# A change to a kernel

A Trainium2 kernel in raw Bass. Each change is traced through the code before it is run; then its result is given, and at the end why.

## The inputs

From the reference program:

~~~python
kernel_name = 'mk_conv_attn_hybrid_d2_conv_nhwc512_r4_d98976'
~~~

The reference program's inputs, by name, type and shape:

~~~text
x: float32 [16, 32, 32, 128]
L0_conv_qkv_w: float32 [384, 128]
L0_conv_q_bias: float32 [128]
L0_conv_v_bias: float32 [128]
L0_conv_logit_scale: float32 [16, 1, 1]
L0_conv_cpb_w1: float32 [128, 2]
L0_conv_cpb_b1: float32 [128]
L0_conv_cpb_w2: float32 [16, 128]
L0_conv_proj_w: float32 [128, 128]
L0_conv_proj_b: float32 [128]
L0_conv_norm1_g: float32 [128]
L0_conv_norm1_b: float32 [128]
L0_conv_fc1_w: float32 [512, 128]
L0_conv_fc1_b: float32 [512]
L0_conv_fc2_w: float32 [128, 512]
L0_conv_fc2_b: float32 [128]
L0_conv_norm2_g: float32 [128]
L0_conv_norm2_b: float32 [128]
L1_attn_Wqkv: float32 [128, 384]
L1_attn_Wout: float32 [128, 128]
L1_attn_bout: float32 [128]
L1_attn_conv_w: float32 [33, 1, 2, 16]
L1_ffn_gate_w: float32 [8, 128]
L1_ffn_gate_b: float32 [8]
L1_ffn_sw1: float32 [2, 512, 128]
L1_ffn_sb1: float32 [2, 512]
L1_ffn_sw2: float32 [2, 128, 512]
L1_ffn_sb2: float32 [2, 128]
L1_ffn_rw1: float32 [8, 512, 128]
L1_ffn_rb1: float32 [8, 512]
L1_ffn_rw2: float32 [8, 128, 512]
L1_ffn_rb2: float32 [8, 128]
~~~

## The kernel

This version passes the check below. Parts that the changes do not touch are left out, as marked.

~~~python
from contextlib import ExitStack
import math
import numpy as np
import concourse.bass as bass
from concourse import mybir
F32 = mybir.dt.float32
F16 = mybir.dt.float16
ALU = mybir.AluOpType
ACT = mybir.ActivationFunctionType
X = mybir.AxisListType.X
C = 128
P = 128
# ... lines 13 to 16 left out
NP = T // P
NH, HD = 16, 8
AH, AD = 8, 16
LM = 64
# ... lines 21 to 24 left out
FC = F // P
# ... lines 26 to 28 left out
TG = 512
NR = 2 * 16 * T // TG + NE - 1
RJ = 33
class Signal:
    def __init__(self, sem, per, by=1):
        self.sem, self.per, self.by = sem, per, by
    def at(self, turn, n):
        return turn * (self.per * self.by) + n * self.by
# ... lines 37 to 66 left out
def build(nc, NB, A, out):
    _, _, _, KY, KX = window_constants()
    with ExitStack() as ctx:
# ... lines 70 to 85 left out
        def apart(eng):
            eng.sem_inc(s_apart, 1)
# ... lines 88 to 112 left out
        xs = nc.dram_tensor("xs_dram", [(NE * RJ + 1) * TG, 2 * C], F16).ap()
# ... lines 114 to 117 left out
        def phase_setup(c1, W):
            with ExitStack() as c2:
# ... lines 120 to 170 left out
                with nc.Block() as block:
# ... lines 172 to 198 left out
                    def _(ac):
# ... lines 200 to 209 left out
                        ac.activation(wvc[:], bank(3)[:, 0:C], ACT.Copy).then_inc(s_ac, 1)
# ... lines 211 to 217 left out
                    def _(ve):
# ... lines 219 to 230 left out
                        for dst, src, at, w in ((qb2, qb, 0, 2 * C), (pb2, projb, 2 * C, C), (fb2, f2b, 3 * C, C)):
                            ve.tensor_copy(b16[:, at:at + w], src[0:64, :]).then_inc(s_ve, 1)
# ... lines 233 to 235 left out
                            ve.tensor_tensor(dst[32:33, :], src[32:33, :], b16[32:33, at:at + w], ALU.subtract).then_inc(s_ve, 1)
# ... lines 237 to 273 left out
        def phase_attention(c1, W):
# ... lines 275 to 291 left out
            on = sb("on", [P, 2, C])
# ... lines 293 to 321 left out
                def real(self):
                    return not isinstance(self.b, int) or 0 <= self.b < NB
# ... lines 324 to 329 left out
            def met(eng, s, q, n=1):
                if q.real():
                    eng.wait_ge(s.sem, (s.per * s.by) * NP * q.b + s.by * (s.per * q.p + n))
# ... lines 333 to 357 left out
            with nc.Block() as block:
# ... lines 359 to 405 left out
                def _(ac):
# ... lines 407 to 415 left out
                    def masked(q, g):
                        if q.real():
                            ac.activation(qm[:, q.u % 2, :, g % 2, :, g // 2, :],
                                          bank(4)[:, 0:2 * P].rearrange("p (a w t) -> p a w t", a=2, w=2), ACT.Copy, scale=msk[:, g:g + 1]).then_inc(qm_ok.sem, 1)
                    def beat(s):
# ... lines 421 to 429 left out
                        else:
                            q = s + 5
                            if q.real():
                                unit(ac, xT_ps, q)
                                met(ac, v_ps, q - 3)
                                ac.activation(xT[:, q.u % 2], bank(5)[:, 0:2 * P].rearrange("p (a t) -> p a t", t=N).unsqueeze(2)
                                              .to_broadcast([P, 4, 2, N]), ACT.Copy).then_inc(xT_ok.sem, 1)
                        q = s - 2
                        if q.real():
                            met(ac, onT_ps, q)
                            met(ac, pj_ps, q - 2)
                            ac.activation(onT[:, q.odd, :], bank(6)[:, 0:P], ACT.Copy).then_inc(onT_ok.sem, 1)
# ... lines 442 to 453 left out
                        if q.real():
                            met(ac, mT_ps, q)
                            met(ac, t_ps, q - 2)
                            ac.activation(mT[:, q.odd, :], bank(5)[:, 0:64].bitcast(F16), ACT.Copy).then_inc(mT_ok.sem, 1)
# ... lines 458 to 542 left out
                def _(pe):
                    high = lambda a: a.bitcast(BF16).rearrange("p (n two) -> p n two", two=2)[:, :, 1]
                    def rows(j):
                        return slice(32 * j, 32 * j + 32)
                    def half(w):
                        return slice(64 * w, 64 * w + 64)
# ... lines 549 to 661 left out
        def phase_mlp(W):
            TURNS = NB // 2
            assert NB % 2 == 0
            with ExitStack() as c1:
# ... lines 666 to 682 left out
                class Group:
# ... lines 684 to 686 left out
                    def real(self):
                        return not isinstance(self.g, int) or 0 <= self.g < TURNS
# ... lines 689 to 695 left out
                def met(eng, s, q, n=1):
                    if q.real():
                        eng.wait_ge(s.sem, (s.per * s.by * 4) * q.g + s.by * (s.per * q.k + n))
# ... lines 699 to 703 left out
                def groups(eng, body):
                    for k in range(-1, 4 * min(2, TURNS - 1)):
                        body(Group(0, k))
                    if TURNS > 3:
                        with eng.Fori(2, TURNS - 1) as g:
                            for k in range(4):
                                body(Group(g, k))
                    for k in range(4):
                        body(Group(TURNS - 1, k))
                    body(Group(TURNS, 0))
                with nc.Block() as block:
                    @block.sync
                    def _(sp):
                        def load(q):
                            if q.real():
                                p = q - 4
                                if p.real():
                                    sp.wait_ge(stored[p.k].sem, 16 * (p.g + 1))
                                    apart(sp)
                                sp.dma_start(xm[:, q.k], q.rows(x1d)).then_inc(x_in[q.k].sem, 16)
                        load(Group(0, 0))
                        def group(s):
                            load(s + 2)
                            q = s - 1
                            if q.real():
                                met(sp, x_ok, q, 4)
                                apart(sp)
                                sp.dma_start(q.rows(mid), xm[:, q.k]).then_inc(stored[q.k].sem, 16)
                        groups(sp, group)
                        for k in range(4):
                            sp.wait_ge(stored[k].sem, 16 * TURNS)
                    @block.gpsimd
                    def _(gp):
                        def group(s):
                            if s.real():
                                landed(gp, s)
                                met(gp, tr_ps, s)
                                apart(gp)
# ... lines 742 to 744 left out
                            if q.real():
                                met(gp, mv_ok, q, 4)
                                apart(gp)
                                gp.tensor_tensor(rstd[:], mv[:, :, 1], eps[:, 0:4], ALU.add).then_inc(ve_ok.sem, 1)
                                met(gp, ve_ok, q)
                                apart(gp)
# ... lines 751 to 753 left out
                    def _(ac):
                        def group(s):
                            for f in range(FC):
# ... lines 757 to 762 left out
                                if f == 1 and q.real():
                                    met(ac, tr_ps, q)
                                    met(ac, h_ps, q - 2, 4)
                                    ac.activation(xh[:, q.r, :], bank(q.r), ACT.Copy).then_inc(hi_ok.sem, 1)
                        groups(ac, group)
                    @block.vector
                    def _(ve):
                        def group(s):
# ... lines 771 to 774 left out
                            def tile_spread(t):
                                met(ve, st_ok, q, t + 1)
                                apart(ve)
# ... lines 778 to 806 left out
                    def _(pe):
# ... lines 808 to 814 left out
                        def hidden(q, f):
                            q, f = q + f // FC, f % FC
                            if q.real():
# ... lines 818 to 822 left out
                                w = slice(f * P, f * P + P)
# ... lines 824 to 844 left out
        def phase_landmarks(lnT, klA, xA, xTA, yA, stR, stC):
            assert NB % 2 == 0
            TURNS = NB // 2
            with ExitStack() as c1:
# ... lines 849 to 880 left out
                class Step:
# ... lines 882 to 885 left out
                    def real(self):
                        return not isinstance(self.g, int) or 0 <= self.g < TURNS
# ... lines 888 to 891 left out
                    def image(self):
                        return self.g * 2 + self.odd
                def met(eng, s, q, n=1):
                    if q.real():
                        eng.wait_ge(s.sem, (s.per * s.by * 8) * q.g + s.by * (s.per * q.k + n))
                def known(eng, s, q, n=1):
                    if q.real():
                        eng.wait_ge(s.sem, (s.per * s.by * 2) * q.g + s.by * (s.per * q.odd + n))
                def steps(eng, body):
                    for k in range(-8, 8):
                        body(Step(0, k))
                    if TURNS > 2:
                        with eng.Fori(1, TURNS - 1) as g:
                            for k in range(8):
                                body(Step(g, k))
                    for k in range(8 if TURNS > 1 else 0):
                        body(Step(TURNS - 1, k))
# ... lines 909 to 911 left out
                with nc.Block() as block:
                    @block.sync
                    def _(sp):
                        sp.dma_start(t_in[:], mid[0].rearrange("(t p) c -> p t c", p=P)).then_inc(t_land.sem, 16)
                        with sp.Fori(1, NB) as b:
                            sp.wait_ge(lt_ps.sem, lt_ps.at(b, 0))
                            apart(sp)
                            sp.dma_start(t_in[:], mid[b].rearrange("(t p) c -> p t c", p=P)).then_inc(t_land.sem, 16)
                    @block.gpsimd
                    def _(gp):
                        def step(j):
                            x, y, z, stage = stages(j)
                            if stage == 0 and y.real():
                                known(gp, x_ok, y)
                                gp.tensor_copy(xA[:, y.image(), :], e2[:].rearrange("p h j -> p (h j)"))\
                                    .then_inc(xkeep_ok.sem, 1)
                            if stage == 1 and x.real():
                                known(gp, lt_ok, x, 2)
                                gp.tensor_copy(lnT[:, x.image(), :], lt[:]).then_inc(lnT_ok.sem, 1)
                            if stage == 2 and z.real():
                                known(gp, var_ok, z)
                                gp.tensor_tensor(rstd[:], rstd[:], nhalf[:, 0:NP], ALU.pow).then_inc(rstd_ok.sem, 1)
                        steps(gp, step)
                    @block.scalar
                    def _(ac):
                        def step(j):
                            x, y, z, stage = stages(j)
                            if j.real():
                                met(ac, p3T_ps, j, 1)
                                met(ac, y_ps, j - 1)
                                ac.activation(p3T[:, 0:4, :].rearrange("p a c -> p (a c)"), bank(4), ACT.Copy)\
                                    .then_inc(p3T_a.sem, 1)
                            q = j + 1
                            if q.real():
                                met(ac, n3_ok, q)
                                met(ac, p3T_ps, q - 2, 2)
                                ac.activation(p3[:, q.k % 2, :], banks(2 * (q.k % 2), 2), ACT.Exp, bias=n3[:, q.h:q.h + 1],
                                              accum_out=sum3[:, q.h:q.h + 1]).then_inc(p3_ok.sem, 1)
                            if stage == 0 and y.real():
                                known(ac, d2_ok, y)
                                ac.activation(e2[:], e2[:], ACT.Exp).then_inc(e2_ok.sem, 1)
                            if stage == 0 and x.real():
                                known(ac, lnT_ok, x - 4)
                                known(ac, v_ps, x - 4, 2)
                                for u in range(2):
                                    known(ac, lt_ps, x, u + 1)
                                    ac.activation(lt[:, 512 * u:512 * u + 512], bank(7), ACT.Copy).then_inc(lt_ok.sem, 1)
                            if stage in (1, 2) and x.real():
                                u = stage - 1
                                known(ac, kT_ps, x, u + 1)
                                met(ac, s3_ps, j)
                                ac.activation(kT[x.odd][:, 512 * u:512 * u + 512], bank(7), ACT.Copy).then_inc(kT_ok.sem, 1)
                            if stage == 1 and y.real():
                                known(ac, xT_ps, y)
                                ac.activation(xTA[:, y.image(), :], bank(7)[0:LM, :], ACT.Copy).then_inc(xT_ok.sem, 1)
                        steps(ac, step)
                    @block.vector
                    def _(ve):
                        def step(j):
# ... lines 971 to 975 left out
                            if stage == 2 and x.real():
                                known(ve, kl_ps, x)
                                ve.tensor_copy(kl[:], bank(7)[:, 0:LM]).then_inc(kl_ok.sem, 1)
                                ve.tensor_copy(klA[:, x.image(), :], bank(7)[:, 0:LM]).then_inc(kl_ok.sem, 1)
# ... lines 980 to 1008 left out
                            if stage == 0 and y.real():
# ... lines 1010 to 1017 left out
                                ve.tensor_reduce(stR[:, y.image(), :], e2[:], X, ALU.add)
# ... lines 1019 to 1024 left out
                            if stage == 2 and y.real():
                                known(ve, xT_ok, y)
                                ve.tensor_reduce(stC[:, y.image(), :], xTA[:, y.image(), :].rearrange("p (h i) -> p h i", h=AH), X, ALU.add)
                            if stage == 2 and z.real():
# ... lines 1029 to 1031 left out
                                for t in range(NP):
                                    known(ve, st_ok, z, t + 1)
                                    apart(ve)
# ... lines 1035 to 1037 left out
                            if j.real():
# ... lines 1039 to 1042 left out
                                for k in range(2):
                                    q = slice(64 * k, 64 * k + 64)
                                    ve.tensor_scalar(yA[q, j.image(), AD * j.h:AD * j.h + AD],
                                                     bank(6)[q, 32 * j.h + AD * k:32 * j.h + AD * k + AD],
# ... lines 1047 to 1049 left out
                        steps(ve, step)
                    @block.tensor
                    def _(pe):
                        def step(j):
# ... lines 1054 to 1109 left out
                            if stage == 1 and y.real():
# ... lines 1111 to 1113 left out
                                apart(pe)
# ... lines 1115 to 1134 left out
                        steps(pe, step)
        def phase_pinv(xA, xTA, yA, zA, stR, stC):
            G = min(4, NB)
            with ExitStack() as c1:
# ... lines 1139 to 1145 left out
                xs = sb("p_xs", [P, G, 4 * LM])
                ay = sb("p_ay", [P, G, 4, LM + AD])
# ... lines 1148 to 1172 left out
                with nc.Block() as block:
# ... lines 1174 to 1177 left out
                    def _(gp):
                        def group(g):
                            for i in range(G):
                                if not first(g):
                                    gp.wait_ge(z_ok.sem, z_ok.at(g - 1, i + 1))
                                gp.tensor_copy(ay[:, i, :, LM:LM + AD],
                                               yA[:, g * G + i, :].rearrange("p (h d) -> p h d", h=4)).then_inc(y_in.sem, 1)
                                gp.tensor_copy(xs[:, i, :], xA[:, g * G + i, :]).then_inc(x_in.sem, 1)
                        groups(gp, group)
                    @block.scalar
                    def _(ac):
                        def bring(g):
                            for i in range(G):
                                if not first(g):
                                    ac.wait_ge(prod.sem, prod.at(g - 1, i + 1))
                                ac.activation(xts[:, i, :], xTA[:, g * G + i, :], ACT.Copy).then_inc(xt_in.sem, 1)
# ... lines 1194 to 1199 left out
                    def _(ve):
# ... lines 1201 to 1218 left out
                        def group(g):
                            def ident_minus(i, k, n):
                                ps = bank(slot(n, i))[:, 0:4 * (LM + AD)].rearrange("p (h j) -> p h j", h=4)[:, :, 0:LM]
# ... lines 1222 to 1227 left out
                            for i in range(G):
                                ve.wait_ge(prod.sem, prod.at(g, i + 1))
                                ps = bank(slot(0, i))[:, 0:4 * (LM + AD)].rearrange("p (h j) -> p h j", h=4)[:, :, 0:LM]
                                ve.tensor_scalar(ay[:, i, :, 0:LM], ps, cc[:, 0:1], None, ALU.mult).then_inc(a_ok.sem, 1)
                            for i in range(G):
                                ve.wait_ge(a_ok.sem, a_ok.at(g, i + 1))
# ... lines 1234 to 1236 left out
                            for it in range(ITERS):
                                for k in (1, 2, 0):
                                    for i in range(G):
                                        ve.wait_ge(prod.sem, prod.at(g, G * n + i + 1))
                                        if k:
                                            ident_minus(i, k, n)
                                        else:
                                            ve.tensor_copy(ay[:, i], bank(slot(n, i))[:, 0:4 * (LM + AD)]
# ... lines 1245 to 1248 left out
                            for i in range(G):
                                ve.wait_ge(prod.sem, prod.at(g, G * n + i + 1))
                                ve.tensor_scalar(zA[:, g * G + i, :], bank(slot(n, i))[:, 0:4 * AD], cc[:, 0:1], None,
# ... lines 1252 to 1254 left out
                    def _(pe):
# ... lines 1256 to 1261 left out
                        def group(g):
                            def each(n, i, width, left, right, stride=LM + AD):
# ... lines 1264 to 1268 left out
                            half = lambda k: slice(64 * k, 64 * k + 64)
                            if not first(g):
                                pe.wait_ge(z_ok.sem, z_ok.at(g, 0))
                            for i in range(G):
                                pe.wait_ge(xt_in.sem, xt_in.at(g, i + 1))
                                apart(pe)
# ... lines 1275 to 1277 left out
                            for it in range(ITERS):
                                for k in range(3):
                                    for i in range(G):
                                        if it == 0 and k == 0:
                                            pe.wait_ge(a_ok.sem, a_ok.at(g, i + 1))
                                        pe.wait_ge(t_ok.sem, t_ok.at(g, G * (n - 1) + i + 1))
                                        apart(pe)
                                        if it == 0 and k == 2:
                                            pe.wait_ge(y_in.sem, y_in.at(g, i + 1))
                                            apart(pe)
# ... lines 1288 to 1291 left out
                                        else:
                                            each(n, i, LM + AD, t, lambda h, q: ay[half(q), i, h, :])
                                    n += 1
                            for i in range(G):
                                pe.wait_ge(a_ok.sem, a_ok.at(g, G * ITERS + i + 1))
                                pe.wait_ge(x_in.sem, x_in.at(g, i + 1))
                                apart(pe)
                                each(n, i, AD, lambda h, q: xs[half(q), i, LM * h:LM * h + LM],
                                     lambda h, q: ay[half(q), i, h, LM:LM + AD], stride=AD)
                        groups(pe, group)
        def phase_mix(lnT, klA, zA, posA, wts):
            assert NB % 2 == 0
            TURNS = NB // 2
            with ExitStack() as c1:
# ... lines 1306 to 1312 left out
                zd = two("m_zd", [P, 4, 2, AD + 1])
# ... lines 1314 to 1345 left out
                idxl = [sb(f"m_idxl{k}", [P, 2, NP], mybir.dt.int32) for k in range(2)]
                xt16 = [sb(f"m_xt16{k}", [P, NP, 2, C], F16) for k in range(2)]
# ... lines 1348 to 1351 left out
                zd_set = sem("m_zd_set")
# ... lines 1353 to 1359 left out
                zd_in, qT_ps, qT_ok, xf_ps, xf_ok, hi_ok, cwT_ok, b_ok = (
                    signal("m_" + k, 2) for k in "zd_in qT_ps qT_ok xf_ps xf_ok hi_ok cwT_ok b_ok".split())
                mv_ok, xn_ok = signal("m_mv_ok", NP), signal("m_xn_ok", NP)
                gate = signal("m_gate", 15)
                pos_ps, run_ok, idx_ok, hi16_ok, xtok_ok = (
                    signal("m_" + k, 1) for k in "pos_ps run_ok idx_ok hi16_ok xtok_ok".split())
                pos = signal("m_pos", 5)
                sent = [signal(f"m_sent{k}", 2 * NP, 16) for k in range(2)]
                s_ps, mx_ok, d_ok, e_ok, eT_ps, eT_ok, o_ps, r_ok, on_ok, onT_ps, onT_ok, w_ps, t2_ok, st_ok = (
                    signal("m_" + k, 1) for k in "s_ps mx_ok d_ok e_ok eT_ps eT_ok o_ps r_ok on_ok onT_ps onT_ok w_ps t2_ok "
                                                 "st_ok".split())
                class Tile:
                    def __init__(self, g, k):
                        self.g, self.k = (g + k // 16 if k // 16 or isinstance(g, int) else g), k % 16
                        self.t = self.k % NP
                        self.odd = self.k // NP
                        self.r = self.k % 2
                    def real(self):
                        return not isinstance(self.g, int) or 0 <= self.g < TURNS
                    def __add__(self, d):
                        return Tile(self.g, self.k + d)
                    def __sub__(self, d):
                        return self + -d
                    def image(self):
                        return self.g * 2 + self.odd
                def met(eng, s, q):
                    if q.real():
                        eng.wait_ge(s.sem, (s.by * 16) * q.g + s.by * (q.k + 1))
                def known(eng, s, q, n=1):
                    if q.real():
                        eng.wait_ge(s.sem, (s.per * s.by * 2) * q.g + s.by * (s.per * q.odd + n))
                def tiles(eng, body):
                    for k in range(-NP, 16 * min(2, TURNS - 1)):
                        body(Tile(0, k))
                    if TURNS > 3:
                        with eng.Fori(2, TURNS - 1) as g:
                            for k in range(16):
                                body(Tile(g, k))
                    for k in range(16):
                        body(Tile(TURNS - 1, k))
                    for k in range(2 * NP):
                        body(Tile(TURNS, k))
                LOADS = ((tri, "tri"), (bout, "bout"), (b2r, "b2r"), (b2s, "b2s"), (tri16, "tri16"),
                         (ebase, "ebase"), (rconst, "rconst"), (rid16, "rid16"))
                with nc.Block() as block:
                    @block.sync
                    def _(sp):
                        for dst, name in LOADS:
                            sp.dma_start(dst[:], A[name]).then_inc(m_load, 16)
                        def step(j):
                            x, w = j + NP, j - 2 * NP
                            if j.t == 1 and x.real():
                                met(sp, t2_ok, j - 2)
                                apart(sp)
                                known(sp, tb_ok, x - NP)
                                apart(sp)
                                sp.dma_start(t_in[x.odd][:], mid[x.image()].rearrange("(t p) c -> p t c", p=P))\
                                    .then_inc(t_land.sem, 16)
                            if j.t == 2 and w.real():
                                known(sp, r_out, w)
                                apart(sp)
                                sp.dma_start(res[w.image()].rearrange("(t p) c -> p t c", p=P), rest[:])\
                                    .then_inc(stored.sem, 16)
                        tiles(sp, step)
                        sp.wait_ge(stored.sem, stored.at(NB, 0))
                    @block.gpsimd
                    def _(gp):
                        n = 0
                        for k in range(2):
                            gp.memset(zd[k][:], 0.0).then_inc(zd_set, 1)
                            n += 1
                        for k in range(2):
                            for half in range(2):
                                gp.wait_ge(zd_set, n)
                                gp.memset(zd[k][64 * half:64 * half + 64, :, half, AD:AD + 1], 1.0).then_inc(zd_set, 1)
                                n += 1
                        gp.wait_ge(zd_set, n)
                        gp.wait_ge(m_load, 16 * len(LOADS))
                        gp.wait_ge(b2s_ok, 1)
                        def step(j):
                            x, y, w = j + NP, j - NP, j - 2 * NP
                            if j.t == 0 and y.real():
                                known(gp, var_ok, y)
# ... lines 1443 to 1452 stand in the diff
                                        known(gp, zd_in, x, 1)
                                    gp.tensor_copy(zd[x.odd][q, :, k, 0:AD],
                                                   zA[q, x.image(), :].rearrange("p (h d) -> p h d", h=4)).then_inc(zd_in.sem, 1)
                                known(gp, zd_in, x, 2)
                            if j.t == 2 and w.real():
                                known(gp, b_ok, w, 2)
                                gp.tensor_tensor(rest[:], rest[:], b2s[:, 0, :].unsqueeze(1).to_broadcast([P, NP, C]), ALU.add)\
                                    .then_inc(r_out.sem, 1)
                            if j.t == 3 and x.real():
                                known(gp, t_land, x)
                                gp.tensor_tensor(t_in[x.odd][:], t_in[x.odd][:], bout[:].unsqueeze(1).to_broadcast([P, NP, C]),
                                                 ALU.add).then_inc(tb_ok.sem, 1)
                            if j.t == 3 and y.real():
                                known(gp, xn_ok, y, NP)
                                old = y - 2 * NP
                                if old.real():
                                    gp.wait_ge(sent[y.odd].sem, sent[y.odd].at(old.g + 1, 0))
                                apart(gp)
                                gp.tensor_copy(xt16[y.odd][:, :, 0, :], xn[:]).then_inc(hi16_ok.sem, 1)
                                known(gp, hi16_ok, y)
                                gp.tensor_tensor(xt16[y.odd][:, :, 1, :], xn[:], xt16[y.odd][:, :, 0, :], ALU.subtract)\
                                    .then_inc(xtok_ok.sem, 1)
# ... lines 1475 to 1491 stand in the diff
                    @block.scalar
                    def _(ac):
                        def step(j):
                            x, y, w = j + NP, j - NP, j - 2 * NP
                            if j.real():
                                met(ac, eT_ps, j)
                                met(ac, o_ps, j - 2)
                                ac.activation(p1T[:, j.r].rearrange("p a c -> p (a c)"), bank(4 + j.r), ACT.Copy)\
                                    .then_inc(eT_ok.sem, 1)
                            q = j - 1
                            if q.real():
                                met(ac, onT_ps, q)
                                met(ac, w_ps, q - 2)
                                ac.activation(onT[:, q.r, :], bank(0)[:, 0:P], ACT.Copy).then_inc(onT_ok.sem, 1)
                            q = j + 1
                            if q.real():
                                met(ac, d_ok, q)
                                ac.activation(e1[:, q.r], e1[:, q.r], ACT.Exp).then_inc(e_ok.sem, 1)
                            if j.t == 0 and w.real():
                                known(ac, cwT_ps, w)
                                for u in range(2):
                                    ac.activation(cwT[:, 512 * u:512 * u + 512], bank((1, 7)[u])[0:NE, :], ACT.Copy)\
                                        .then_inc(cwT_ok.sem, 1)
                            if j.t == 1 and x.real():
                                met(ac, w_ps, j - 2)
                                ac.activation(lt[x.odd][:], lnT[:, x.image(), :], ACT.Copy).then_inc(lt_in.sem, 1)
                            if j.t == 2 and x.real():
                                for u in range(2):
                                    known(ac, qT_ps, x, u + 1)
                                    ac.activation(qT[x.odd][:, 512 * u:512 * u + 512], bank((1, 7)[u]), ACT.Copy)\
                                        .then_inc(qT_ok.sem, 1)
                            if j.t == 3 and y.real():
                                known(ac, lg_ps, y - NP)
                                known(ac, lo_ok, y - NP)
                                known(ac, keep_ok, y - NP)
                                for u in range(2):
                                    known(ac, xf_ps, y, u + 1)
                                    s = slice(512 * u, 512 * u + 512)
                                    ac.activation(xf[:, s], bank((1, 7)[u]), ACT.Copy).then_inc(xf_ok.sem, 1)
                                    ac.activation(xh[:, s], bank((1, 7)[u]), ACT.Copy).then_inc(hi_ok.sem, 1)
                            if j.t == 5 and y.real():
                                known(ac, gate, y, 3)
                                ac.activation(lg[:], lg[:], ACT.Exp).then_inc(ex_ok.sem, 1)
                        tiles(ac, step)
                    @block.vector
                    def _(ve):
                        ve.wait_ge(m_load, 16 * len(LOADS))
                        ve.tensor_tensor(b2s[:, 0, :], b2s[:, 0, :], b2s[:, 1, :], ALU.add).then_inc(b2s_ok, 1)
                        ve.memset(run16[:], 0.0).then_inc(run_set, 1)
                        def soft(q):
                            met(ve, s_ps, q)
                            met(ve, eT_ps, q - 2)
                            s = bank(2 + q.r).rearrange("p (h l) -> p h l", h=AH)
                            ve.tensor_reduce(m1[:, q.r, :], s, X, ALU.max).then_inc(mx_ok.sem, 1)
                            met(ve, mx_ok, q)
                            ve.tensor_tensor(e1[:, q.r], s, m1[:, q.r, :].unsqueeze(2).to_broadcast([P, AH, LM]),
                                             ALU.subtract).then_inc(d_ok.sem, 1)
                        def normed(q):
                            met(ve, o_ps, q)
                            met(ve, onT_ps, q - 2)
                            o = bank(6)[:, 0:AH * (AD + 1)].rearrange("p (h d) -> p h d", h=AH)
                            ve.reciprocal(r1[:, q.r, :], o[:, :, AD]).then_inc(r_ok.sem, 1)
                            met(ve, r_ok, q)
                            ve.tensor_tensor(on[:, q.r, :].rearrange("p (h d) -> p h d", h=AH), o[:, :, 0:AD],
                                             r1[:, q.r, :].unsqueeze(2).to_broadcast([P, AH, AD]), ALU.mult)\
                                .then_inc(on_ok.sem, 1)
                        def add_out(q):
                            met(ve, w_ps, q)
                            known(ve, tb_ok, q)
                            ve.tensor_tensor(t2[q.odd][:, q.t, :], bank(0)[:, C:2 * C], t_in[q.odd][:, q.t, :], ALU.add)\
                                .then_inc(t2_ok.sem, 1)
                            met(ve, t2_ok, q)
# ... lines 1564 to 1589 left out
                        def gate_choose(y):
# ... lines 1591 to 1613 left out
                            ve.tensor_reduce(wts[:, y.image(), :], wprod[:].rearrange("p k t e -> p (k t) e"), X, ALU.add)
                        def positions(w):
# ... lines 1616 to 1629 left out
                            old = w - 2 * NP
                            if old.real():
                                ve.wait_ge(sent[w.odd].sem, sent[w.odd].at(old.g + 1, 0))
                            known(ve, pos, w, 4)
                            ve.tensor_copy(idxl[w.odd][:], posf[:]).then_inc(idx_ok.sem, 1)
                            ve.tensor_copy(posA[:, w.image(), :], posf[:].rearrange("p k t -> p (k t)")).then_inc(pos.sem, 1)
                        def step(j):
                            x, y, w = j + NP, j - NP, j - 2 * NP
                            if (j + 1).real():
                                soft(j + 1)
                            if j.t == 1 and w.real():
                                known(ve, b_ps, w)
                                known(ve, stored, w - NP)
                                for u in range(2):
                                    ve.tensor_tensor(rest[:, 4 * u:4 * u + 4, :].rearrange("p t c -> p (t c)"), bank((1, 7)[u]),
                                                     t2[w.odd][:, 4 * u:4 * u + 4, :].rearrange("p t c -> p (t c)"), ALU.add)\
                                        .then_inc(b_ok.sem, 1)
                            if j.real():
                                normed(j)
                            if j.t == 1 and w.real():
                                positions(w)
                            if (j - 1).real():
                                add_out(j - 1)
                            if j.t == 0 and y.real():
                                for t in range(NP):
                                    met(ve, st_ok, y + t)
                                    apart(ve)
                                    ve.bn_aggr(mv[:, t, :], st[:, t, :]).then_inc(mv_ok.sem, 1)
                                known(ve, mv_ok, y, NP)
                                ve.tensor_scalar(rstd[:], mv[:, :, 1], 1e-5, None, ALU.add).then_inc(var_ok.sem, 1)
                            if j.t == 2 and x.real():
                                ve.tensor_tensor(klm[x.odd][:], klA[:, x.image(), :].unsqueeze(1).to_broadcast([P, AH, LM]),
                                                 headmask[:].unsqueeze(2).to_broadcast([P, AH, LM]), ALU.mult)\
                                    .then_inc(klm_ok.sem, 1)
                            if j.t == 2 and y.real():
                                known(ve, rstd_ok, y)
                                known(ve, xtok_ok, y - NP)
                                for t in range(NP):
                                    ve.tensor_scalar(xn[:, t, :], t2[y.odd][:, t, :], mv[:, t, 0:1], rstd[:, t:t + 1],
                                                     ALU.subtract, ALU.mult).then_inc(xn_ok.sem, 1)
                            if j.t == 5 and y.real():
                                gate_logits(y)
                                known(ve, xf_ok, y, 2)
                                known(ve, hi_ok, y, 2)
                                ve.tensor_tensor(x16[:, y.image(), T:2 * T], xf[:], xh[:], ALU.subtract).then_inc(lo_ok.sem, 1)
                            if j.t == 6 and y.real():
                                gate_compare(y)
                            if j.t == 7 and y.real():
                                gate_choose(y)
                        tiles(ve, step)
                    @block.tensor
                    def _(pe):
                        pe.wait_ge(m_load, 16 * len(LOADS))
                        def step(j):
                            x, y, w = j + NP, j - NP, j - 2 * NP
                            if j.real():
                                met(pe, e_ok, j)
                                met(pe, eT_ok, j - 2)
# ... lines 1688 to 1700 left out
                            if q.real():
                                met(pe, on_ok, q)
                                met(pe, t2_ok, q - 1)
# ... lines 1704 to 1720 left out
                            if j.t == 1 and w.real():
# ... lines 1722 to 1727 left out
                                at = bank(6)[:, 256:256 + NP * NE]
                                pe.matmul(at, tri16[:], mk16[:].rearrange("p t e -> p (t e)"), start=True, stop=False,
                                          skip_group_check=True)
                                for d in range(1, NP):
                                    pe.matmul(at[:, d * NE:NP * NE], ones16[:], mk16[:, 0:NP - d].rearrange("p t e -> p (t e)"),
                                              start=False, stop=False, skip_group_check=True)
                                pe.matmul(at.rearrange("p (t e) -> p t e", e=NE), ones16[:],
# ... lines 1735 to 1738 left out
                            if j.real():
                                met(pe, eT_ok, j)
                                known(pe, zd_in, j, 2)
                                met(pe, on_ok, j - 1)
                                for h in range(4):
                                    n = 2 * (AD + 1)
                                    i = pe.matmul(bank(6)[:, n * h:n * h + n], p1T[:, j.r, h, :],
                                                  zd[j.odd][:, h].rearrange("p a d -> p (a d)"), start=True, stop=True)
                                i.then_inc(o_ps.sem, 1)
                            if q.real():
                                met(pe, onT_ok, q)
                                pe.matmul(bank(0)[:, C:2 * C], onT[:, q.r, :], wout[:], start=True, stop=False)
                                pe.matmul(bank(0)[:, C:2 * C], lt[q.odd][:, q.t * P:(q.t + 1) * P], wvc[:], start=False,
                                          stop=True).then_inc(w_ps.sem, 1)
# ... lines 1753 to 1773 left out
                        tiles(pe, step)
        def phase_experts(lnT, posA, wts):
            NRC = NR * FC
            NQ = 2 * NB
            NC = NRC + NQ * 2 * FC
            with ExitStack() as c1:
# ... lines 1780 to 1817 left out
                idx_ok = sem("e_idx_ok")
# ... lines 1819 to 1833 left out
                with nc.Block() as block:
                    @block.sync
                    def _(sp):
                        xv = lambda r: xs[bass.ds(r, TG), :].rearrange("(t p) c -> p t c", p=P)
                        sp.wait_ge(zero_ok, 1)
                        sp.dma_start(xs[NE * RJ * TG:(NE * RJ + 1) * TG, :].rearrange("(t p) c -> p t c", p=P), zero[:])\
                            .then_inc(filled, 16)
                        sp.wait_ge(pad_ok, 1)
                        for e in range(NE):
                            at = sp.value_load(pad[0:1, e:e + 1], min_val=0, max_val=NE * RJ * TG)
                            sp.dma_start(xv(at), zero[:]).then_inc(filled, 16)
                        sp.wait_ge(filled, 16 * (NE + 1))
                        sp.wait_ge(tab_ok, 2)
                        def load(s):
# ... lines 1848 to 1850 left out
                            sp.dma_start_transpose(xt[:, s % 3], xs[bass.ds(f * TG, TG), :]).then_inc(xt_in[s % 3], 16)
# ... lines 1852 to 1877 left out
                    def _(gp):
                        gp.memset(zero[:], 0.0).then_inc(zero_ok, 1)
                        gp.wait_ge(idx_ok, NE)
                        for k in range(2):
                            gp.wait_ge(y_out[k], 16 * ((NR - k + 1) // 2))
                        for q in range(NQ):
                            if q >= 2:
                                gp.wait_ge(sum_ok, SUMS * (q - 1))
                            for t in range(4):
                                for k in range(2):
                                    i = k * NP + 4 * (q % 2) + t
                                    gp.indirect_dma_start(
                                        out=got[:, q % 2, k, t, :], out_offset=None, in_=ys,
                                        in_offset=bass.IndirectOffsetOnAxis(idx[:, q // 2, i:i + 1], 0))\
# ... lines 1892 to 1911 left out
                    def _(ve):
# ... lines 1913 to 1947 left out
                        def packed(e):
                            pos = posA[:].rearrange("p b i -> p (b i)")
                            if e == NE:
                                ve.wait_ge(idx_ok, NE - 1)
                                ve.tensor_copy(idx[:].rearrange("p b i -> p (b i)"), posY[:]).then_inc(idx_ok, 1)
# ... lines 1953 to 1956 left out
                            if e > 1:
                                ve.wait_ge(idx_ok, e - 1)
                            ve.tensor_tensor(posY[:], posY[:] if e > 1 else pos, off[:], ALU.add).then_inc(idx_ok, 1)
# ... lines 1960 to 1980 left out
                        for c in range(NC):
# ... lines 1982 to 1998 left out
                            else:
                                q, at = (c - NRC) // (2 * FC), (c - NRC) % (2 * FC)
                                if q == 0 and at == 1:
                                    keep(NR - 1)
                                if q >= 1 and at == 1:
                                    shared_sum(q - 1)
                                if q >= 1 and 2 <= at < 6:
                                    routed_sum(q - 1, at - 2)
# ... lines 2007 to 2010 left out
                    def _(pe):
# ... lines 2012 to 2024 left out
                        def hidden(c):
# ... lines 2026 to 2029 left out
                            w = slice(f * P, f * P + P)
# ... lines 2031 to 2044 left out
                        def output(c):
# ... lines 2046 to 2056 left out
                            for t in range(4):
                                o = bank(4 + n % 2)[:, C * t:C * t + C]
                                g = slice(t * P, t * P + P)
# ... lines 2060 to 2082 left out
        zA = sb("zA", [P, NB, 4 * AD])
        with ExitStack() as c2:
# ... lines 2085 to 2090 left out
            phase_landmarks(lnT, klA, xA, xTA, zA, stR, stC)
            phase_ends()
            phase_pinv(xA, xTA, zA, zA, stR, stC)
# ... lines 2094 to 2096 left out
        phase_mix(lnT, klA, zA, posA, wts)
        phase_ends()
        phase_experts(lnT, posA, wts)
def host_arrays(inp):
# ... lines 2101 to 2103 left out
    I = {k: np.asarray(v) for k, v in inp.items()}
# ... lines 2105 to 2109 left out
    hh, cc = np.meshgrid(np.arange(AH), np.arange(AD), indexing="ij")
# ... lines 2111 to 2151 left out
def kernel(**inputs):
# ... lines 2153 to 2158 left out
    NB = arrays["in_x"].shape[0]
# ... lines 2160 to 2163 left out
~~~

## The check

Each version is built for the chip and then run in the instruction-level simulator with its race detector on. The run must end, and the outputs must be finite and agree with the reference within bounds. A version can fail by a data race, a semaphore race, a deadlock, NaN or inf, wrong values, a read of memory that it has not written, or a refusal by the build. The simulator fills memory that was never written with NaN and refuses most reads of bytes that still belong to an earlier tile. The race detector takes semaphore waits and drains, with what follows from them, as order. Queue order serves between TensorE's matmuls and transposes, except in the row-tile case below; on another engine it does not order a compute instruction's write after an earlier compute instruction's read, whatever the distance. It also counts as data races, when nothing orders them, two engines on one PSUM bank and 32-partition quadrant, reads included; two matmuls from different row tiles of one tiling mode into one bank and quadrant; and two Pool instructions in which different Q7 cores both read or both write the same 16 partitions, the cores being counted from each operand's start partition. A wait on an engine's compute instruction covers its earlier compute instructions. Most reads of SBUF or PSUM bytes last written under another tensor's name are refused, padding included.

## Change 1, to the kernel above

~~~diff
--- before.py
+++ after.py
@@ -1443,10 +1443,6 @@
                                 gp.tensor_tensor(rstd[:], rstd[:], nhalf[:, 0:NP], ALU.pow).then_inc(rstd_ok.sem, 1)
                             if j.t == 1 and x.real():
                                 met(gp, w_ps, j - 2)
-                                old = w - NP
-                                if old.real():
-                                    gp.wait_ge(sent[old.odd].sem, sent[old.odd].at(old.g + 1, 0))
-                                    apart(gp)
                                 for k in range(2):
                                     q = slice(64 * k, 64 * k + 64)
                                     if k:
@@ -1475,17 +1471,27 @@
                             if j.t == 5 and y.real():
                                 known(gp, hi_ok, y, 2)
                                 gp.tensor_copy(x16[:, y.image(), 0:T], xh[:]).then_inc(keep_ok.sem, 1)
-                            if j.t >= 2 and w.real():
-                                if j.t == 2:
-                                    known(gp, idx_ok, w)
-                                    known(gp, xtok_ok, w)
-                                    apart(gp)
-                                for n in range(8 * (j.t - 2) // 3, 8 * (j.t - 1) // 3):
-                                    t, k = n // 2, n % 2
-                                    gp.indirect_dma_start(
-                                        out=xs, out_offset=bass.IndirectOffsetOnAxis(idxl[w.odd][:, k, t:t + 1], 0),
-                                        in_=xt16[w.odd][:, t].rearrange("p h c -> p (h c)"), in_offset=None)\
-                                        .then_inc(sent[w.odd].sem, 16)
+                            def scatter(v, n):
+                                t, k = n // 2, n % 2
+                                gp.indirect_dma_start(
+                                    out=xs, out_offset=bass.IndirectOffsetOnAxis(idxl[v.odd][:, k, t:t + 1], 0),
+                                    in_=xt16[v.odd][:, t].rearrange("p h c -> p (h c)"), in_offset=None)\
+                                    .then_inc(sent[v.odd].sem, 16)
+                            if j.t == 2 and w.real():
+                                old = w - NP
+                                if old.real():
+                                    gp.wait_ge(sent[old.odd].sem, sent[old.odd].at(old.g + 1, 0))
+                                known(gp, idx_ok, w)
+                                known(gp, xtok_ok, w)
+                                apart(gp)
+                            v, at = (w, j.t - 2) if j.t >= 2 else (w - NP, j.t + 6)
+                            if v.real():
+                                met(gp, eT_ok, j)
+                                apart(gp)
+                                scatter(v, 2 * at)
+                                met(gp, t2_ok, j - 1)
+                                apart(gp)
+                                scatter(v, 2 * at + 1)
                         tiles(gp, step)
                         for k in range(2):
                             gp.wait_ge(sent[k].sem, sent[k].at(TURNS, 0))
~~~

### Trace

1. Hunks in order.
 - Hunk 1, gpsimd, `j.t == 1 and x.real()`: removes the wait on `sent[old.odd]` for `old = w - NP` and its `apart(gp)`. `met(gp, w_ps, j - 2)` and the `zd` copies stay.
 - Hunk 2, end of the gpsimd `step`: replaces the scatter loop (`xs`, `idxl`, `xt16`, `sent[k]`, steps t = 2..7). The new form has a `scatter(v, n)` helper, the moved `sent` wait plus `idx_ok` and `xtok_ok` waits at t = 2, a pair of scatters per step with the last two pairs moved to t = 0 and 1 of the next image, and new waits on `eT_ok` at j and `t2_ok` at j - 1.
 - The loop driver `tiles` and the closing wait after `tiles(gp, step)` are unchanged.

2. Constants. NP = 8: TURNS = NB // 2, a turn is 16 tiles, and each image takes 8. `sent` is `signal(..., 2 * NP, 16)`, so per = 16, by = 16, and `at(turn, 0)` = 256 * turn. One image must therefore issue 16 scatters of +16.

3. Old distribution. `range(8*(t-2)//3, 8*(t-1)//3)` gives n = 0..1 at t=2, 2..4 at t=3, 5..7 at t=4, 8..9 at t=5, 10..12 at t=6 and 13..15 at t=7. That is 16 scatters inside the eight steps in which `w` names the image.

4. New distribution. `v, at = (w, j.t - 2) if j.t >= 2 else (w - NP, j.t + 6)`. For t = 2..7, `at` is 0..5, so n = 0..11 goes to image w. For t = 0, 1, `at` is 6, 7, so n = 12..15 goes to image w - 8. Per image the set is 0..15 with no gap, provided the two steps of the following image run. Inside `scatter`, n = 15 gives t = 7, k = 1, within `idxl [P, 2, NP]` and `xt16 [P, NP, 2, C]`.

5. First trips. At j = Tile(1,0), w = Tile(0,0) and v = j - 24 = Tile(-1,8), not real, so nothing is sent. At j = Tile(1,2), w = Tile(0,2) is real and `old` = Tile(-1,10) is not, so scatters 0 and 1 of image 0 go out. At Tile(1,7), 10 and 11. At Tile(1,8), v = Tile(0,0), odd 0, n = 12, 13. At Tile(1,9), n = 14, 15. `sent[0]` reaches 256. At Tile(1,10), w = Tile(0,10) and `old` = Tile(0,2), whose wait is `at(1,0)` = 256: satisfiable.

6. Middle trip in `Fori(2, TURNS - 1)`, where it is emitted. At j = Tile(g,0), v = Tile(g-2,8): real for g = 2, since that is turn 0. At t = 2 with odd 0, `old` = w - 8 = Tile(g-2,10), and `sent[1]` must reach 256*(g-1). All its scatters were issued by Tile(g,1). It closes.

7. Do the moved scatters read overwritten sources? `xt16[y.odd]` is rewritten at t = 3 for y = j - 8, behind `gp.wait_ge(sent[y.odd].sem, sent[y.odd].at(old.g + 1, 0))` with `old` = y - 16 = j - 24. That is exactly the image whose last pairs go at t = 0 and 1 of this same image span. They are issued two steps earlier on this queue, so the wait covers their completion. For `idxl[w.odd]`, vector waits in `positions(w)` on `old = w - 2*NP`. Image w - 16 got its last pair at steps 24 and 25 after its own start, while `positions(w)` runs at 33 after it. Both buffers are guarded by the full count of 256.

8. Does the later scatter lose its source waits? The pair at t = 0, 1 belongs to an image whose `idx_ok` and `xtok_ok` waits were met at t = 2 of the previous span on the same queue. Those waits precede the later DMAs, so the order holds.

9. Does the removed wait protect `zd`? The block writes `zd[x.odd]` and reads `zA`; the scatters touch neither. The guard printed for that block is `met(gp, w_ps, j - 2)`, which stays. It closes.

10. Can the new waits cycle? `met(gp, eT_ok, j)` needs scalar's first instruction of step j. `met(gp, t2_ok, j - 1)` needs vector's `add_out(j - 1)` in step j, which itself waits `w_ps` at j - 1 and `tb_ok` of that image. `tb_ok` was produced by gpsimd one image earlier, and `zd_in` for tensor's step j also comes from an earlier span. At t = 1, vector first runs `positions(w)`, whose `sent` wait is met by older scatters. Within gpsimd's step j nothing follows the scatters, so the printed lines show no engine needing gpsimd's step j + 1 first. Lines 1564-1589 and the tensor gaps are unseen. Beyond the last real tile, in Tile(TURNS, k), `j.real()` is false and the `eT_ok` wait emits nothing; at k = 0, j - 1 is real and its count is reachable.

11. Last trips. `tiles` ends with `for k in range(2 * NP): body(Tile(TURNS, k))`, that is k = 0..15. Does every image get its t = 0, 1 pairs?
 - Image with odd 0 of turn TURNS-1: w is at Tile(TURNS, 0..7), so n = 0..11 goes at k = 2..7. At k = 8, v = Tile(TURNS,8) - 24 = Tile(TURNS-1,0), n = 12, 13; at k = 9, n = 14, 15. `sent[0]` ends at 256*TURNS.
 - Image with odd 1 of turn TURNS-1: w is at Tile(TURNS, 8..15), so n = 0..11 goes at k = 10..15. Its n = 12..15 would need j - 24 = Tile(TURNS-1, 8) and (TURNS-1, 9), which is k = 16 and 17. Neither body is emitted.

12. Final count. `sent[1]` receives 256*(TURNS-1) + 12*16 = 256*TURNS - 64. The closing code is `for k in range(2): gp.wait_ge(sent[k].sem, sent[k].at(TURNS, 0))`. For k = 1 it asks for 256*TURNS. The only printed increments of `sent[1]` are the scatters, and none remain. The shortfall of 64 is the same for every even NB.

13. Weighing. The buffer reuse, source waits and new pacing waits of steps 5 to 10 close on the printed lines. The tail does not: four scatters of the last image are never issued, and gpsimd stays at its last wait on every schedule, so the block never ends. The missing rows of `xs` would also spoil values, but the run would stop before any comparison. The forecast is a hang at the end of `phase_mix`.

Verdict before the run: it deadlocks (chance of passing: 2 in 100).

### Result

The version failed with a data race.

~~~text
RaceCondition: Serialization hazard (Pool instruction with Q7 core 4 reading SBUF partitions 64-79 then Pool instruction with Q7 core 0 reading SBUF partitions 64-79): the earlier instruction completes at semaphore $138 >= 224 and engine Pool has only waited for $138 >= 0 when the current instruction issues; two Q7 cores both reading, or both writing, the same 16 SBUF partitions at the same time can corrupt data and hang the Pool engine (seen on trn2 hardware). Make the Pool engine wait for the earlier instruction's completion before it issues the current one.
Earlier instruction:
I-31745 :  PL DMACopy out=[dt.float16@xs_dram_set:[[256, 135680], [1, 256]]] in=[dt.float16@m_xt160_set+1536:[[2048, 128], [1, 256]], dt.int32@m_idxl0_set+14:[[16, 128], [1, 1]], R[Pool_last_index_31743]] queue=qPoolDynamic mode=Copy oob_is_err=True cce_op=AluOpType.bypass single_packet=False ant_dge_precooked=False  update:S[m_sent0]+=16
Current instruction:
I-31749 :  PL TensorCopy wait:S[m_zd_in]>=9 out=[dt.float32@m_zd0_set+8721:[[136, 64], [34, 4], [1, 16]]] in=[dt.float32@zA_set+65792:[[1024, 64], [1, 64]]]  update:S[m_zd_in]++1
~~~

## Trying a fix

The message's earlier line is the scatter with `idxl` offset 14: k = 1, t = 6, n = 13 of image 0, issued at Tile(1,8); 14 * 16 = 224. The current line is the k = 1 `zd` copy for image 4 at Tile(1,9). It starts at partition 64, so core 0 reads what core 4 reads for the scatter. The removed `sent` wait separated them; step 9 missed that role. The repair waits for 14 scatters of `w - NP` before the copies; 16 would deadlock, since the last two follow. `known(gp, zd_in, x, 2)` already guards the copies against later scatters. Steps 11 and 12 also hold: scatters 12 to 15 of the last image are never issued. Two further gpsimd steps supply them without touching other engines.

~~~diff
--- before.py
+++ after.py
@@ -1444,4 +1444,8 @@
                             if j.t == 1 and x.real():
                                 met(gp, w_ps, j - 2)
+                                old = w - NP
+                                if old.real():
+                                    gp.wait_ge(sent[old.odd].sem, sent[old.odd].at(old.g, 14))
+                                    apart(gp)
                                 for k in range(2):
                                     q = slice(64 * k, 64 * k + 64)
@@ -1494,4 +1498,6 @@
                                 scatter(v, 2 * at + 1)
                         tiles(gp, step)
+                        for k in range(2):
+                            step(Tile(TURNS, 2 * NP + k))
                         for k in range(2):
                             gp.wait_ge(sent[k].sem, sent[k].at(TURNS, 0))
~~~

At t = 1 exactly 14 scatters of that image are issued, so the wait is reachable; earlier images were waited for at t = 2, and scatters 14 and 15 follow the wait. The two extra steps have only `v` real, as Tile(TURNS-1,8) and Tile(TURNS-1,9), and bring `sent[1]` to 256*TURNS. The remaining risk is a dependency in unseen lines, notably behind the new `eT_ok` and `t2_ok` waits, or an effect of the added `apart` increments. Chance of passing: 88 in 100.

The patched version passed the check.

The patched version passed, and it was not run on a chip. The patch cures the core overlap: the wait for 14 scatters completes each one in flight before the `zd` copies. It gives up overlap of scatters 0 to 13 with both copies, though only the k = 1 copy starts at 64; under `if k:` the wait would also do. The change's spread stays. The hang that the second hunk addresses was never run, so that hunk is not proven alone.

## Why change 1 failed

The deciding rule stands under "The check" and in the message: two Pool instructions whose different Q7 cores read the same 16 partitions need a completion wait between them, shared bytes or not. Before the change the full-count wait on `sent` directly before the copies gave it. A chip is exposed too: the message says the overlap was seen on trn2 hardware, where it can corrupt data and hang Pool, and the Trainium skill's GPSIMD page says consecutive Pool instructions are no barrier between cores.

The trace in hindsight. The forecast was wrong at step 9. It asked whether the removed wait protects `zd`, answered "the scatters touch neither", and named `met(gp, w_ps, j - 2)` as the guard. It assumed that only shared bytes matter.

The printed `q = slice(64 * k, 64 * k + 64)` and the place of the removed wait, before the copies, made its second role visible.

Step 13 then ranked the hang first, although the race comes well before the end of the block.

Steps 11 and 12 recount correctly. That hang was not run, and the patched version issues the missing scatters with `step(Tile(TURNS, 2 * NP + k))` for k = 0, 1.

To carry over. When a wait on Pool instructions, DMAs included, is moved or deleted, compare the start partition of each operand of the following Pool instructions with those of the Pool instructions still in flight. A start of 64 against 0 needs a completion wait or an explicit drain where Q7 cores read both operands, or write both, and the two operands cover some of the same 16-partition groups, even when the two share no buffer.
